# A change to a kernel

A Trainium2 kernel in Tile. Each change is traced through the code before it is run; then its result is given, and at the end why.

## The inputs

From the reference program:

~~~python
kernel_name = 'mk_adj_ffn_d1_adj_256_a23c91'
def setup_inputs(seed: int = 0):
    np.random.seed(seed)
    _w = jnp.asarray
    def _rec_inputs():
        import jax
        import jax.numpy as jnp
        _gk = jax.random.key(seed)
        x = -0.000929 + 1 * jax.random.normal(jax.random.fold_in(_gk, 1), (4096, 256), jnp.float32)
        _w = (1.0 + jnp.arange(4096, dtype=jnp.float32)) ** -0.5
        _w = _w / _w.mean()
        _pij = jnp.clip(0.0078125 * _w[:, None] * _w[None, :], 0.0, 1.0)
        _a = jax.random.uniform(jax.random.fold_in(_gk, 2), (4096, 4096)) < _pij
        adj = _a.astype(jnp.int32)
        return x, adj
    x, adj = _rec_inputs()
    def _L0_gnn_setup():
        import jax, jax.numpy as jnp
        import numpy as np
        N, IN_DIM, OUT_DIM, HEADS = (4096, 256, 256, 4)
        HEAD_DIM = OUT_DIM // HEADS
        NEG_INF = -9000000000000000.0
        LN_EPS = 1e-05
        key = jax.random.key(seed)
        ks = jax.random.split(key, 8)
        x = jax.random.normal(ks[0], (N, IN_DIM), dtype=jnp.float32)
        adj = jax.random.randint(ks[1], (N, N), 0, 2, dtype=jnp.int32)
        W = jax.random.normal(ks[2], (HEADS, IN_DIM, HEAD_DIM), dtype=jnp.float32) * (1.0 / np.sqrt(IN_DIM))
        a1 = jax.random.normal(ks[3], (HEADS, HEAD_DIM), dtype=jnp.float32) * (1.0 / np.sqrt(2 * HEAD_DIM))
        a2 = jax.random.normal(ks[4], (HEADS, HEAD_DIM), dtype=jnp.float32) * (1.0 / np.sqrt(2 * HEAD_DIM))
        Wr = jax.random.normal(ks[5], (IN_DIM, OUT_DIM), dtype=jnp.float32) * (1.0 / np.sqrt(IN_DIM))
        br = jax.random.normal(ks[6], (OUT_DIM,), dtype=jnp.float32) * 0.01
        gamma = jnp.ones((OUT_DIM,), dtype=jnp.float32)
        beta = jnp.zeros((OUT_DIM,), dtype=jnp.float32)
        return {'x': x, 'adj': adj, 'W': W, 'a1': a1, 'a2': a2, 'Wr': Wr, 'br': br, 'gamma': gamma, 'beta': beta}
    _L0_gnn_all = _L0_gnn_setup()
    _L0_gnn_in = {k: v for k, v in _L0_gnn_all.items() if k in ('W', 'a1', 'a2', 'Wr', 'br', 'gamma', 'beta', )}
    del _L0_gnn_all
    def _L0_ffn_setup():
        import jax, jax.numpy as jnp
        import numpy as np
        TOP_K = 2
        key = jax.random.key(seed)
        ks = jax.random.split(key, 4)
        B, L, D, H, E = (8, 4096, 256, 1024, 8)
        s = 0.02
        return {'x': jax.random.normal(ks[0], (B, L, D), jnp.float32), 'Wg': jax.random.normal(ks[1], (D, E), jnp.float32) * s, 'bg': jnp.zeros((E,), jnp.float32), 'W1': jax.random.normal(ks[2], (E, D, H), jnp.float32) * s, 'b1': jnp.zeros((E, H), jnp.float32), 'W2': jax.random.normal(ks[3], (E, H, D), jnp.float32) * s, 'b2': jnp.zeros((E, D), jnp.float32)}
    _L0_ffn_all = _L0_ffn_setup()
    _L0_ffn_in = {k: v for k, v in _L0_ffn_all.items() if k in ('Wg', 'bg', 'W1', 'b1', 'W2', 'b2', )}
    del _L0_ffn_all
    return {
        "x": x,
        "adj": adj,
        "L0_gnn_W": _L0_gnn_in["W"],
        "L0_gnn_a1": _L0_gnn_in["a1"],
        "L0_gnn_a2": _L0_gnn_in["a2"],
        "L0_gnn_Wr": _L0_gnn_in["Wr"],
        "L0_gnn_br": _L0_gnn_in["br"],
        "L0_gnn_gamma": _L0_gnn_in["gamma"],
        "L0_gnn_beta": _L0_gnn_in["beta"],
        "L0_ffn_Wg": _L0_ffn_in["Wg"],
        "L0_ffn_bg": _L0_ffn_in["bg"],
        "L0_ffn_W1": _L0_ffn_in["W1"],
        "L0_ffn_b1": _L0_ffn_in["b1"],
        "L0_ffn_W2": _L0_ffn_in["W2"],
        "L0_ffn_b2": _L0_ffn_in["b2"],
    }
~~~

## The kernel

This version passes the check below. Parts that the changes do not touch are left out, as marked.

~~~python
from contextlib import ExitStack
import concourse.bass as bass
import concourse.tile as tile
from concourse import bass_isa, mybir
from concourse._compat import with_exitstack
from concourse.bass import ts
from concourse.masks import make_identity
F32 = mybir.dt.float32
I32 = mybir.dt.int32
BF16 = mybir.dt.bfloat16
AF = mybir.ActivationFunctionType
OP = mybir.AluOpType
AX = mybir.AxisListType
PSUM = bass.MemoryType.PSUM
P = 128
EPS = 1e-5
SLOPE = 0.2
SPREAD = 40.0
BIG = 1e30
TINY = 1e-27
CH = P
TT = 2 * CH
WT = 3 * CH
LIST = 36 * CH
def over_partitions(vec, n):
    return bass.AP(tensor=vec.tensor, offset=vec.offset, ap=[[0, P], [1, n]])
# ... lines 27 to 46 left out
):
    nc = tc.nc
    N, D = x.shape
    H, _, K = W.shape
    E, _, F = W1.shape
    NT = N // P
    DC = D // P
    FC = F // P
    B = 512
    NB = N // B
    HB = 2
    R = HB * B
    NR = N // R
    EARLY = -(-(2 * (N - R) - E * (TT - 1)) // TT)
    LATE = (2 * N + E * (TT - 1)) // TT - EARLY
    SURE, SURE_WIDE = 14, 2
    KT = -(-N // TT)
    LAG = 6
    W_1, W_2, ID, FIRST, RW = D, D + 1, D + 2, D + 3, D + 4
    TB = B // P
    HK = H * K
    Q = 32
    const = ctx.enter_context(tc.tile_pool(name="const", bufs=1))
    small = ctx.enter_context(tc.tile_pool(name="small", bufs=3))
    ident = const.tile([P, P], F32)
    make_identity(nc, ident)
    made = nc.cur_bb.bb.instructions[-1]
    lists = nc.dram_tensor("lists", [E * LIST, RW], F32, kind="Internal").ap()
    parts = nc.dram_tensor("parts", [H, N], F32, kind="Internal").ap()
    residual = nc.dram_tensor("residual", [N, D], F32, kind="Internal").ap()
    wg = const.tile([P, DC, Q], F32)
    nc.vector.memset(wg, 0.0)
    bgb = const.tile([P, E], F32)
    def numbers(name, shape, pattern, base=0, step=0):
        t = const.tile(shape, F32, name=name)
        with tc.issue_after(made):
            nc.gpsimd.iota(
                t, pattern=pattern, base=base, channel_multiplier=step,
                allow_small_or_imprecise_dtypes=True,
            )
        return t
# ... lines 88 to 92 left out
    before = const.tile([P, P], BF16)
    all1 = const.tile([P, P], BF16)
# ... lines 95 to 99 left out
    token16 = const.tile([P, 2], BF16)
    def made_of_numbers():
        nc.vector.tensor_scalar(before, ahead, 0.0, None, op0=OP.is_gt)
        nc.vector.tensor_copy(token16, token[:, :2])
    others = const.tile([CH, E], F32)
    def rows_of(mat, b):
        return mat[ts(b, B), :].rearrange("(t p) d -> p t d", p=P)
    def rstd_of(var, n, part=1.0):
        v = small.tile([P, n], F32, tag="v", name="v")
        nc.vector.tensor_scalar(v, var, part, EPS, op0=OP.mult, op1=OP.add)
        s = small.tile([P, n], F32, tag="s", name="s")
        nc.scalar.activation(s, v, AF.Sqrt)
        r = small.tile([P, n], F32, tag="r", name="r")
        nc.vector.reciprocal(r, s)
        q = small.tile([P, n], F32, tag="q", name="q")
# ... lines 115 to 119 left out
    def root_of(var, n, part=1.0):
        v = small.tile([P, n], F32, tag="v", name="v")
        nc.vector.tensor_scalar(v, var, part, EPS, op0=OP.mult, op1=OP.add)
        r = small.tile([P, n], F32, tag="r", name="r")
        nc.vector.tensor_scalar(
            r.bitcast(I32), v.bitcast(I32), -0.5, 1597463007.0, op0=OP.mult, op1=OP.add
        )
        q = small.tile([P, n], F32, tag="q", name="q")
        for _ in range(3):
# ... lines 129 to 132 left out
    def moments(src):
        mv = small.tile([P, TB, 2], F32, tag="mv", name="mv")
        for t in range(TB):
            st = small.tile([P, 6], F32, tag="st", name="st")
            nc.vector.bn_stats(st, src[:, t, :])
            nc.vector.bn_aggr(mv[:, t, :], st)
        return mv
    def sums_of(name):
        return small.tile([P, TB], F32, tag=name, name=name)
    def spread(src, total, junk):
        off = sums_of("off")
        nc.vector.tensor_scalar(off, total, -1.0 / D, None, op0=OP.mult)
        square = sums_of("square")
        for t in range(TB):
            nc.scalar.activation(
                junk[:, t, :], src[:, t, :], AF.Square, bias=off[:, t : t + 1],
                accum_out=square[:, t : t + 1],
            )
        return off, square
    moe = ctx.enter_context(tc.tile_pool(name="moe", bufs=1))
    fin = ctx.enter_context(tc.tile_pool(name="fin", bufs=1))
    ps = ctx.enter_context(tc.tile_pool(name="ps", bufs=1, space=PSUM))
    gam = fin.tile([P, D], F32)
    bet = fin.tile([P, D], F32)
    hbar = fin.tile([P, H // 2], F32)
    home = [fin]
    def large(name):
        return home[0].tile([P, TB, D], F32, tag="large", name=name, bufs=3)
    def first_large(name):
        return fin.tile([P, TB, D], F32, tag="first", name=name, bufs=2)
    def loaded(name):
        return fin.tile([P, TB, D], F32, tag="loaded", name=name, bufs=2)
    def residuals(name):
        return fin.tile([P, TB, D], F32, tag="residual", name=name, bufs=1)
    def bank(shape, name):
        return ps.tile(shape, F32, tag="bank", name=name, bufs=3)
    tiny = fin.tile([P, 1], F32)
    nc.vector.memset(tiny, TINY)
    xr0 = moe.tile([CH, 2, RW], F32)
    w10 = moe.tile([P, DC, F], F32)
    b1r = moe.tile([E * FC, P], F32)
    bT = moe.tile([P, FC, E], F32)
    def turn_biases():
        pb = bank([P, E * FC], "pb")
        nc.tensor.transpose(pb, b1r, ident[: E * FC, : E * FC])
        nc.vector.tensor_copy(bT, pb.rearrange("p (e f) -> p f e", e=E))
    plans = [moe]
    def moe_tile(name, shape, dtype=F32):
        return plans[0].tile(shape, dtype, name=name, bufs=1)
    def tables(tag, width):
        return {
# ... lines 184 to 188 left out
            "float": moe_tile(f"float{tag}", [P, 2, width]),
            "int": moe_tile(f"int{tag}", [P, 2, width], I32),
            "past": moe_tile(f"past{tag}", [P, width, E]),
            "parts": 3 if tag == "w" else 2,
            "upto": moe_tile(f"upto{tag}", [P, E]),
        }
    def whole(name, n, least):
        more = moe_tile(f"more{name}", [P, E, KT])
        less = moe_tile(f"less{name}", [P, E])
        nc.vector.tensor_scalar(less, n, least, None, op0=OP.subtract)
        nc.vector.tensor_tensor(
            more, less.unsqueeze(2).to_broadcast([P, E, KT]),
            steps.unsqueeze(1).to_broadcast([P, E, KT]), OP.is_gt,
        )
        tiles = moe_tile(f"tiles{name}", [P, E])
        nc.vector.tensor_reduce(tiles, more, AX.X, OP.add)
        return tiles
    def plan(t, width, n, tiles, used):
# ... lines 207 to 227 left out
        )
        if used is not None:
            nc.vector.tensor_tensor(
                past, own, used.unsqueeze(1).to_broadcast(wide), OP.mult
# ... lines 232 to 247 left out
        return t
    early, rest, broad = tables("e", EARLY), {}, {}
    used = moe_tile("used", [P, E])
    count = moe_tile("count", [P, 3], I32)
    def plan_early():
        n = moe_tile("ne", [P, E])
        nc.vector.tensor_tensor(n, filled, starts, OP.subtract)
        tiles = whole("e", n, TT - 0.5)
        plan(early, EARLY, n, tiles, None)
        nc.vector.tensor_tensor(used, early["upto"], tiles, OP.subtract)
        nc.vector.tensor_scalar(used, used, -1.0, float(EARLY), op0=OP.mult, op1=OP.add)
        nc.vector.tensor_scalar(used, used, 0.0, None, op0=OP.max)
        nc.vector.tensor_tensor(used, used, tiles, OP.min)
    def plan_rest():
        plans[0] = work
        rest.update(tables("r", LATE))
        broad.update(tables("w", E))
        n = moe_tile("nr", [P, E])
# ... lines 266 to 270 left out
        tiles = whole("r", left, 0.0)
# ... lines 272 to 274 left out
        nc.vector.tensor_scalar(full, tiles, 2.0, None, op0=OP.is_ge)
        nc.vector.tensor_tensor(odd, odd, full, OP.mult)
        nc.vector.scalar_tensor_tensor(tiles, odd, -2.0, tiles, op0=OP.mult, op1=OP.add)
        plan(rest, LATE, n, tiles, used)
        nc.vector.tensor_tensor(used, used, tiles, OP.add)
        plan(broad, E, n, odd, used)
        counts = moe_tile("counts", [P, 3])
        nc.vector.tensor_copy(counts[:, 0:1], rest["upto"][:, E - 1 :])
        nc.vector.tensor_copy(counts[:, 1:2], broad["upto"][:, E - 1 :])
        more = moe_tile("more", [P, 2])
        nc.vector.tensor_scalar(more[:, 0:1], counts[:, 0:1], SURE + 0.5, None, op0=OP.is_gt)
        nc.vector.tensor_scalar(
            more[:, 1:2], counts[:, 1:2], SURE_WIDE + 0.5, None, op0=OP.is_gt
        )
        nc.vector.tensor_reduce(counts[:, 2:3], more, AX.X, OP.max)
        nc.vector.tensor_copy(count, counts)
        for t, name in (rest, "r"), (broad, "w"):
            width = t["own"].shape[1]
            spare = moe_tile(f"spare{name}", [CH, width, t["parts"]])
# ... lines 294 to 309 left out
        nc.gpsimd.memset(zeros, 0.0)
        ends = moe_tile("ends", [1, E], I32)
        nc.vector.tensor_copy(ends, filled[0:1, :])
        for e in range(E):
# ... lines 314 to 322 left out
    def after(ins, other, reason):
        tc.add_manual_dep(
            ins, other.name,
            mybir.DependencyInfo(mybir.DependencyClass.Sync, mybir.DependencyReason.DATA),
            reason=reason,
        )
    last = [None]
    def queue(ins):
        if last[0] is not None:
            tc.add_manual_dep(
                ins.ins, last[0],
                mybir.DependencyInfo(
                    mybir.DependencyClass.NoSync, mybir.DependencyReason.DATA
                ),
                reason="the order of the tiles in TensorE",
            )
        last[0] = ins.ins.name
    ordered = [False]
    def order_of(ins):
        if ordered[0]:
            queue(ins)
    why = "the table holds nothing else"
    def entry(t, row, i, top):
        return nc.values_load(
            t["int"][0:1, row, i : i + 1], engines=[mybir.EngineType.SP],
            min_val=0, max_val=top, skip_runtime_bounds_check_because=why,
        )
    def load_rows_of(t, i, xr):
        rows = t["parts"] * CH
        first = entry(t, 1, i, E * LIST - WT)
        ins = nc.sync.dma_start(
            xr, lists[bass.ds(first, rows), :].rearrange("(c p) d -> p c d", p=CH)
        ).ins
        for i in listed:
            after(ins, i, "rows of the tile")
    def load_first(t, i, w1):
        e = entry(t, 0, i, E - 1)
        nc.sync.dma_start(w1, W1[bass.ds(e, 1)].rearrange("o (c p) f -> p (o c) f", p=P))
    with ExitStack() as layer:
        gat = layer.enter_context(tc.tile_pool(name="gat", bufs=1))
        wall = gat.tile([P, DC, HK + 2 * H], F32)
        wr = gat.tile([P, DC, D], F32)
        brm = gat.tile([P, D], F32)
# ... lines 366 to 376 left out
        def rest_of_loads():
            nc.gpsimd.dma_start(wg[:, :, :E], Wg.rearrange("(c p) e -> p c e", p=P))
            nc.gpsimd.dma_start(bgb, over_partitions(bg, E))
            nc.gpsimd.dma_start(gam, over_partitions(gamma, D))
            nc.gpsimd.dma_start(bet, over_partitions(beta, D))
            nc.gpsimd.dma_start(b1r, b1.rearrange("e (c p) -> (e c) p", p=P))
        all1f = gat.tile([P, P], F32)
        nc.vector.memset(all1f, 1.0)
        limit = gat.tile([P, H], F32)
        flag = gat.tile([P, 1], I32)
        def scores_weights():
# ... lines 388 to 396 left out
            sq = gat.tile([P, DC, H], F32)
            nc.vector.tensor_tensor(sq, wall[:, :, HK : HK + H], wall[:, :, HK : HK + H], OP.mult)
            pl = bank([P, H], "plim")
            for c in range(DC):
                nc.tensor.matmul(pl, all1f, sq[:, c, :], start=(c == 0), stop=(c == DC - 1))
            r, v = root_of(pl, H, 1.01 * D)
            nc.vector.tensor_tensor(limit, v, r, OP.mult)
            wide = gat.tile([P, 1], F32)
            nc.vector.tensor_reduce(wide, limit, AX.X, OP.max)
            nc.vector.tensor_scalar(flag, wide, 0.5 * SPREAD, None, op0=OP.is_gt)
        er0 = gat.tile([P, H, R], F32)
        er1 = gat.tile([P, H, R], F32)
        first_masks = er1[:, :2].rearrange("p h r -> p (h r)").bitcast(BF16)
        first_masks = first_masks.rearrange("p (t r) -> p t r", t=TB)
        ha = gat.tile([P, NT, HK], F32)
        unit = gat.tile([P, NT, H, HB + 1], F32)
        nc.gpsimd.memset(unit, 0.0)
        sums = gat.tile([P, DC, NB], F32)
        eb = gat.tile([P, NT, H], F32)
        acc = [
            [
                ps.tile([P, B], F32, tag=f"acc{half}{i}", name=f"acc{half}{i}")
# ... lines 419 to 422 left out
        den = ps.tile([P, B], F32, tag="den")
        nc.vector.memset(den, 0.0)
        turned = {}
        def norm_block(b):
            xb = loaded("xb")
            if b == 0:
                for t in range(TB):
                    nc.sync.dma_start(xb[:, t, :], x[ts(t, P), :])
            else:
                nc.sync.dma_start(xb, rows_of(x, b))
            mv = moments(xb)
            r, _ = root_of(mv[:, :, 1], TB)
            if b == 0:
                off = sums_of("off")
                step.append(nc.vector.scalar_tensor_tensor(
                    off, mv[:, :, 0], -1.0, r, op0=OP.mult, op1=OP.mult
                ).ins)
            pt = [bank([P, B], f"pt{c}") for c in range(DC)]
            for t in range(TB):
                xn = fin.tile([P, D], F32, tag="xn", name="xn", bufs=2)
                if b == 0:
# ... lines 444 to 446 left out
                    )
                else:
                    nc.vector.tensor_scalar(
                        xn, xb[:, t, :], mv[:, t, 0:1], r[:, t : t + 1],
                        op0=OP.subtract, op1=OP.mult,
                    )
                for c in range(DC):
                    nc.tensor.transpose(pt[c][:, ts(t, P)], xn[:, ts(c, P)], ident)
            xT = (first_large if b < 2 else large)("xT")
            xT = xT.rearrange("p t d -> p (t d)").rearrange("p (c i) -> p c i", c=DC)
            for c in range(DC):
# ... lines 458 to 461 left out
        def project_block(b, apart):
            xT = turned[b]
            sc = small.tile([P, TB, 2 * H], F32, tag="sc", name="sc")
# ... lines 465 to 469 left out
            for t in range(TB):
                ph = bank([P, HK + 2 * H], "ph")
                for c in range(DC):
                    nc.tensor.matmul(
                        ph, xT[:, c, ts(t, P)], wall[:, c, :],
                        start=(c == 0), stop=(c == DC - 1),
                    )
                mine = ha[:, b * TB + t, :].rearrange("p (h k) -> p h k", h=H)
                h4 = ph[:, :HK].rearrange("p (h k) -> p h k", h=H)
                if apart:
# ... lines 480 to 487 left out
                    nc.vector.tensor_tensor(
                        mine, h4, ed.unsqueeze(2).to_broadcast([P, H, K]), OP.mult
                    )
                else:
                    nc.vector.tensor_copy(sc[:, t, :], ph[:, HK:])
                    nc.scalar.copy(mine, h4)
                if t % 2 == 0:
                    pr = bank([P, 2, D], "pr")
                for c in range(DC):
                    nc.tensor.matmul(
# ... lines 498 to 506 left out
            part = small.tile([P, H, TB], F32, tag="part", name="part")
            turn = part.rearrange("p h t -> p t h")
            if apart:
                nc.scalar.activation(eb[:, here, :], cols, AF.Exp, scale=1.0 - SLOPE)
                nc.vector.tensor_scalar(turn, rows, 0.0, None, op0=OP.max)
                nc.scalar.activation(part, part, AF.Exp, scale=SLOPE - 1.0)
            else:
                nc.vector.tensor_copy(eb[:, here, :], cols)
                nc.vector.tensor_copy(turn, rows)
            store_parts(b, part, nc.scalar if b == 1 else nc.gpsimd)
        def project_first():
            sc = small.tile([P, TB, 2 * H], F32, tag="sc", name="sc")
# ... lines 519 to 530 left out
            part = small.tile([P, H, TB], F32, tag="part", name="part")
# ... lines 532 to 538 left out
            nc.scalar.activation(eb[:, :TB, :], cols, AF.Exp, scale=1.0 - SLOPE)
            step.append(stored)
            for t in range(TB):
                ins = nc.vector.tensor_tensor(
# ... lines 543 to 545 left out
                ).ins
            step.append(ins)
        def residual_first():
            rb = residuals("rb")
            for t in range(0, TB, 2):
                pr = bank([P, 2, D], "pr")
                for k in range(2):
                    for c in range(DC):
# ... lines 554 to 561 left out
        def store_parts(b, part, queue_of):
            pp = bank([H * TB, P], "pp")
            nc.tensor.transpose(pp, part.rearrange("p h t -> p (h t)"), ident)
            sp = small.tile([H * TB, P], F32, tag="sp", name="sp")
            nc.scalar.copy(sp, pp)
            return queue_of.dma_start(
                parts[:, ts(b, B)].rearrange("h (t p) -> h t p", p=P),
                sp,
            ).ins
        def load_rows(er, b, n, queue_of):
            src = parts[:, b * B : (b + n) * B]
            queue_of.dma_start(
                er,
                bass.AP(
                    tensor=src.tensor, offset=src.offset, ap=[[0, P], [N, H], [1, n * B]]
                ),
            )
        def mean_of_h():
            xm = small.tile([P, DC], F32, tag="xm", name="xm", bufs=1)
            nc.vector.tensor_reduce(xm, sums, AX.X, OP.add)
            nc.vector.tensor_scalar(xm, xm, 1.0 / N, None, op0=OP.mult)
            pm = bank([P, H // 2], "pm")
            for i in range(H // 2):
                for c in range(DC):
                    nc.tensor.matmul(
                        pm[:, i : i + 1], wall[:, c, ts(i, P)], xm[:, c : c + 1],
                        start=(c == 0), stop=(c == DC - 1),
                    )
            nc.vector.tensor_scalar(hbar, pm, TINY, None, op0=OP.mult)
        def load_adj(pool, rows, j, n, bufs):
            at = pool.tile([P, n, len(rows)], I32, tag="adj", name="adj", bufs=bufs)
            nc.sync.dma_start(
                at,
                adjT[j * P : (j + n) * P, rows.start : rows.stop].rearrange(
                    "(t p) i -> p t i", p=P
                ),
            )
            return at
        def sum_rows(w, j, halves):
            for half in halves:
                for h in (1, 0, 3, 2):
                    queue(nc.tensor.matmul(
                        acc[half][h // 2][ts(h % 2, K), :], ha[:, j, ts(h, K)], w[half][h],
                        start=(j == 0), stop=(j == NT - 1),
                    ))
        def sum_weights(w, j, halves):
            for half in halves:
                for h in reversed(range(H)):
                    queue(nc.tensor.matmul(
                        den[h * Q : h * Q + HB, :],
                        unit[:, j, h, 1 - half : 1 - half + HB], w[half][h],
                        start=(j == 0 and half == 0), stop=(j == NT - 1 and half == HB - 1),
                    ))
        def attend(w, j, halves):
            for add in (sum_rows, sum_weights) if j % 2 == 0 else (sum_weights, sum_rows):
                add(w, j, halves)
        def route_block(b, y, total, junk):
            off, square = spread(y, total, junk)
            yield
            r = rstd_of(square, TB, 1.0 / D)
            nc.vector.tensor_tensor(off, off, r, OP.mult)
            xe = fin.tile([P, TB, RW], F32, tag="xe", name="xe", bufs=2)
            for t in range(TB):
# ... lines 625 to 627 left out
                )
            yield
            yield from route_rows(b, xe)
        def route_rows(b, xe):
            xT = large("xT").rearrange("p t d -> p (t d)").rearrange("p (c i) -> p c i", c=DC)
            for c in range(DC):
                pt = bank([P, B], "ptx")
                for t in range(TB):
                    order_of(nc.tensor.transpose(pt[:, ts(t, P)], xe[:, t, ts(c, P)], ident))
                nc.scalar.copy(xT[:, c, :], pt)
            yield
            pl = bank([P, P], "pl")
            for c in range(DC):
                for t in range(TB):
# ... lines 642 to 645 left out
            lT = small.tile([P, P], F32, tag="lT", name="lT", bufs=2)
            nc.scalar.copy(lT, pl)
            if ordered[0]:
                yield
            pg = bank([P, TB, Q], "pg")
            order_of(nc.tensor.transpose(pg.rearrange("p t q -> p (t q)"), lT, ident))
            full = [P, TB, E]
            lg = small.tile(full, F32, tag="lg", name="lg")
# ... lines 654 to 656 left out
            if not ordered[0]:
                yield
            oh = small.tile([P, 2, TB, E], F32, tag="oh", name="oh")
            m = small.tile([P, 2, TB], F32, tag="mm", name="mm")
            for k in range(2):
# ... lines 662 to 667 left out
                f = small.tile([P, TB], F32, tag="first", name="first")
# ... lines 669 to 677 left out
            d = small.tile([P, TB], F32, tag="d", name="d")
            nc.vector.tensor_tensor(d, m[:, 1, :], m[:, 0, :], OP.subtract)
            th = small.tile([P, TB], F32, tag="th", name="th")
            nc.scalar.activation(th, d, AF.Tanh, scale=0.5)
            p1 = small.tile([P, TB], F32, tag="p1", name="p1")
# ... lines 683 to 687 left out
            )
            yield
            on = small.tile([P, TB + 1, E], BF16, tag="on", name="on")
            nc.vector.tensor_tensor(on[:, :TB], oh[:, 0], oh[:, 1], OP.add)
            nc.vector.memset(on[:, TB], 0.0)
            pk = bank([P, TB + 1, E], "pk")
            order_of(nc.tensor.matmul(pk, before, on, start=True, stop=False))
            for t in range(TB):
                order_of(nc.tensor.matmul(
                    pk[:, t + 1 :, :], all1,
                    on[:, t : t + 1, :].to_broadcast([P, TB - t, E]),
                    start=False, stop=(t == TB - 1),
                ))
            rank = small.tile(full, F32, tag="rank", name="rank")
# ... lines 702 to 708 left out
            pos = small.tile([P, 2, TB], F32, tag="pos", name="pos")
            nc.vector.tensor_reduce(pos, oh, AX.X, OP.add)
            at = small.tile([P, 2, TB], I32, tag="at", name="at")
            nc.vector.tensor_copy(at, pos)
            if b == 0:
                missed = small.tile([P, 2, E], F32, tag="missed", name="missed", bufs=1)
# ... lines 715 to 724 left out
                )
                po = bank([CH, E], "po")
                hit = home[0].tile([P, 2, E, CH], BF16, tag="large", name="hit", bufs=3)
                for t in range(2):
# ... lines 729 to 732 left out
                for e in range(E):
                    for t in range(2):
                        nc.tensor.matmul(
                            po[:, e : e + 1], hit[:, t, e, :], token16[:, t : t + 1],
                            start=(t == 0), stop=(t == 1),
                        )
                nc.vector.tensor_copy(others, po)
            for t in range(TB):
                for k in range(2):
# ... lines 742 to 745 left out
                    for i in listed:
                        tc.declare_no_dep(ins, i.name, reason="other places of the lists")
                    listed.append(ins)
        def finish_blocks(a):
            u = fin.tile([P, HB, H // 2, B], F32, tag="u", name="u", bufs=1)
            ud = fin.tile([P, B], F32, tag="ud", name="ud", bufs=1)
            for half in range(HB):
                for i in range(H // 2):
                    nc.scalar.activation(
                        u[:, half, i], acc[half][i], AF.Identity, bias=hbar[:, i : i + 1]
                    )
            nc.scalar.activation(ud, den, AF.Identity, bias=tiny)
            yield
            pd = bank([P, TB, H, Q], "pd")
            for t in range(TB):
                nc.tensor.transpose(
                    pd[:, t].rearrange("p h q -> p (h q)"), ud[:, ts(t, P)], ident
                )
            z = small.tile([P, TB, H, HB], F32, tag="z", name="z")
            nc.vector.reciprocal(z, pd[:, :, :, :HB])
            yield
            for half in range(HB):
                yield from finish_block(a * HB + half, u[:, half], z[:, :, :, half])
        def finish_block(b, u, z):
            xb = loaded("xf")
# ... lines 771 to 775 left out
            for t in range(TB):
                if t % 2 == 0:
                    pt = bank([P, 2, HK], "ptr")
                for i in range(H // 2):
                    nc.tensor.transpose(pt[:, t % 2, ts(i, P)], u[:, i, ts(t, P)], ident)
# ... lines 781 to 785 left out
                if t % 2:
                    yield
            m = large("m")
            nc.scalar.activation(m, y, AF.Relu, scale=-1.0)
            nc.scalar.activation(m, m, AF.Exp, scale=-1.0)
            yield
            nc.vector.scalar_tensor_tensor(y, y, 0.0, m, op0=OP.max, op1=OP.add)
            total = sums_of("total")
# ... lines 794 to 798 left out
            off, square = spread(y, total, m)
            yield
            r = rstd_of(square, TB, 1.0 / D)
            for t in range(TB):
                nc.vector.scalar_tensor_tensor(
                    y[:, t, :], y[:, t, :], off[:, t : t + 1], gam, op0=OP.add, op1=OP.mult
                )
            yield
            total = sums_of("total")
            for t in range(TB):
# ... lines 809 to 812 left out
            nc.gpsimd.dma_start(rows_of(out, b), y)
            yield from route_block(b, y, total, m)
        def loads_of(b, room):
            xb, rb = loaded("xf"), room("rb")
            nc.sync.dma_start(rb, rows_of(residual, b))
            nc.sync.dma_start(xb, rows_of(x, b))
            return xb, rb
        def sums_out():
            u = fin.tile([P, HB, H // 2, B], F32, tag="u", name="u", bufs=1)
            ud = fin.tile([P, B], F32, tag="ud", name="ud", bufs=1)
            for half in range(HB):
                nc.scalar.activation(
                    u[:, half, 0], acc[half][0], AF.Identity, bias=hbar[:, 0:1]
                )
                nc.vector.tensor_scalar(
                    u[:, half, 1], acc[half][1], hbar[:, 1:2], None, op0=OP.add
                )
            nc.scalar.activation(ud, den, AF.Identity, bias=tiny)
            return u, ud
        def turn_sums(ud):
            pd = bank([P, TB, H, Q], "pd")
            for t in range(TB):
                queue(nc.tensor.transpose(
                    pd[:, t].rearrange("p h q -> p (h q)"), ud[:, ts(t, P)], ident
                ))
            z = small.tile([P, TB, H, HB], F32, tag="z", name="z")
            nc.vector.reciprocal(z, pd[:, :, :, :HB])
            return z
        def last_block(b, u, z, given):
            xb, rb = given
            y = large("y")
            for t in range(0, TB, 2):
                pt = bank([P, 2, HK], "ptr")
                for k in range(2):
                    for i in range(H // 2):
# ... lines 848 to 878 left out
            xe = fin.tile([P, TB, RW], F32, tag="xe", name="xe", bufs=2)
# ... lines 880 to 884 left out
            for _ in range(4):
                yield
            yield from route_rows(b, xe)
        def first_tile():
            plan_early()
            load_rows_of(early, 0, xr0)
            load_first(early, 0, w10)
        def fresh():
            last[0] = None
            listed.clear()
        def load_mask(a, j, am=None):
            at = load_adj(gat, range(a * R, (a + 1) * R), j, 1, 3)
            if am is None:
                am = gat.tile([P, R], BF16, tag="am", name="am", bufs=3)
            nc.scalar.activation(am, at[:, 0], AF.Relu)
            nc.scalar.activation(am, am, AF.Sign)
            return am
        warm = gat.tile([P, 1], F32)
# ... lines 903 to 923 left out
        with tc.If(general > 0) as chosen:
            with tc.tile_pool(name="gen", bufs=2) as work:
                home[0] = work
                full = [P, H, B]
                for b in range(NB):
                    if b > 1:
                        norm_block(b)
                    project_block(b, False)
                mean_of_h()
                for b in range(NB):
                    mine = range(b * B, (b + 1) * B)
                    rows, top = er0[:, :, :B], er0[:, :, B:]
                    load_rows(rows, b, 1, nc.scalar)
                    nc.vector.memset(top, -BIG)
                    for j in range(NT):
                        if j % 2 == 0:
                            at = load_adj(work, mine, j, 2, 2)
                        off = work.tile([P, B], F32, tag="off", name="off")
                        nc.vector.tensor_scalar(
# ... lines 943 to 947 left out
                                op0=OP.add, op1=OP.max,
                            )
                    mx = er1[:, :, :B]
                    nc.gpsimd.partition_all_reduce(mx, top, P, bass_isa.ReduceOp.max)
                    nc.vector.tensor_tensor(mx, mx, rows, OP.add)
                    nc.vector.scalar_tensor_tensor(
                        mx, mx, SLOPE, mx, op0=OP.mult, op1=OP.max
                    )
                    for j in range(NT):
                        if j % 2 == 0:
                            at = load_adj(work, mine, j, 2, 2)
                        off = work.tile([P, B], F32, tag="off", name="off")
                        nc.vector.tensor_scalar(
                            off, at[:, j % 2, :], 0.0, -BIG, op0=OP.is_le, op1=OP.mult
                        )
                        w = work.tile(full, F32, tag="w", name="w", bufs=2)
                        for h in range(H):
                            nc.vector.tensor_scalar(
                                w[:, h, :], rows[:, h, :], eb[:, j, h : h + 1], None,
                                op0=OP.add,
                            )
                        nc.vector.scalar_tensor_tensor(
                            w, w, SLOPE, w, op0=OP.mult, op1=OP.max
                        )
                        nc.vector.tensor_tensor(w, w, mx, OP.subtract)
                        nc.vector.tensor_tensor(
                            w, w, off.unsqueeze(1).to_broadcast(full), OP.add
                        )
                        nc.scalar.activation(w, w, AF.Exp)
                        attend({b % HB: [w[:, h, :] for h in range(H)]}, j, [b % HB])
                    if b % HB == HB - 1 and b + 1 < NB:
                        for _ in finish_blocks(b // HB):
                            pass
                turn_biases()
                first_tile()
                home[0] = fin
        fresh()
        with chosen.Else():
            with tc.tile_pool(name="sep", bufs=2) as work:
                def weigh(er, am, j, halves):
                    here = slice(halves[0] * B, (halves[-1] + 1) * B)
                    w = [[] for half in range(HB)]
                    for h in range(H):
                        wh = work.tile([P, R], F32, tag="w", name="w", bufs=10)
                        nc.vector.scalar_tensor_tensor(
                            wh[:, here], er[:, h, here], eb[:, j, h : h + 1], am[:, here],
                            op0=OP.max, op1=OP.mult,
                        )
                        for half in range(HB):
                            w[half].append(wh[:, ts(half, B)])
                    return w
                both = list(range(HB))
                turn_biases()
                ers = [er0, er1]
                er = er0
                pending = None
                for a in range(NR):
                    later = None
                    for j in range(NT):
                        if a == 0 and j % TB == 0 and j // TB + 2 < NB:
                            norm_block(j // TB + 2)
                        if a == 0 and j < TB:
                            am = first_masks[:, j]
                            if j > 1:
                                load_mask(a, j, am)
                            attend(weigh(er, am, j, [0]), j, [0])
                            if j == TB - 1:
                                project_block(1, True)
                                load_rows(er[:, :, B:], 1, 1, nc.sync)
                                for i in range(TB):
                                    attend(weigh(er, first_masks[:, i], i, [1]), i, [1])
                            continue
                        if a == 0 and j % TB == 0 and j // TB + 1 < NB:
                            project_block(j // TB + 1, True)
                        attend(weigh(er, load_mask(a, j), j, both), j, both)
                        if pending and j:
                            next(pending, None)
                            if j % 2 and a + 1 == NR:
                                next(pending, None)
                        if a + 1 == NR and j == 29:
                            first_tile()
                        if j == 20 and a + 1 < NR:
                            later = ers[(a + 1) % 2]
                            load_rows(later, (a + 1) * HB, HB, nc.scalar)
                    if a == 0:
                        mean_of_h()
                    er = later
                    if a + 1 < NR:
                        pending = finish_blocks(a)
                        next(pending)
    work = ctx.enter_context(tc.tile_pool(name="ffn", bufs=2))
    early_rows = [xr0]
    def fetch(t, i):
        nch = t["parts"]
        if t is early:
            xr = early_rows[i]
        else:
            xr = work.tile([CH, t["parts"], RW], F32, tag="xr", name="xr")
            load_rows_of(t, i, xr)
        if t is early and i == 0:
            w1 = w10
        else:
            w1 = work.tile([P, DC, F], F32, tag="w1", name="w1")
            load_first(t, i, w1)
        e = entry(t, 0, i, E - 1)
        w2 = work.tile([P, FC, D], F32, tag="w2", name="w2")
        nc.sync.dma_start(w2, W2[bass.ds(e, 1)].rearrange("o (c p) d -> p (o c) d", p=P))
        b2b = work.tile([CH, D], F32, tag="b2b", name="b2b")
        nc.sync.dma_start(b2b, b2[bass.ds(e, 1)].to_broadcast([CH, D]))
        job = {"t": t, "i": i, "xr": xr, "w1": w1, "w2": w2, "nch": nch, "b2b": b2b}
        job["into"] = out[: N - R] if t is early else out
        return job
    given_out = []
    def prepare(job):
        t, i, xr, nch = job["t"], job["i"], job["xr"], job["nch"]
        spread = [P, FC, E]
        bo = work.tile(spread, F32, tag="bo", name="bo")
        nc.vector.tensor_tensor(
            bo, bT, t["own"][:, i, :].unsqueeze(1).to_broadcast(spread), OP.mult
        )
        bias = work.tile([P, FC], F32, tag="bias", name="bias", bufs=3)
        nc.vector.tensor_reduce(bias, bo, AX.X, OP.add)
        ids = work.tile([CH, nch], I32, tag="ids", name="ids", bufs=EARLY + LAG)
        if t is early:
            nc.vector.tensor_copy(ids, xr[:, :, ID])
        else:
            no = work.tile([CH, nch], F32, tag="no", name="no")
            nc.vector.scalar_tensor_tensor(
                no, inside[:, :nch], t["rows"][:CH, i : i + 1], t["spare"][:, i, :],
                op0=OP.is_ge, op1=OP.mult,
            )
            nc.vector.tensor_tensor(ids, no, xr[:, :, ID], OP.add)
        mark = t["mark"][:CH, i : i + 1]
        one = work.tile([CH, nch], F32, tag="one", name="one")
        nc.vector.scalar_tensor_tensor(
            one, xr[:, :, FIRST], mark, xr[:, :, W_1], op0=OP.is_equal, op1=OP.mult
        )
        share = work.tile([CH, nch], F32, tag="share", name="share", bufs=EARLY + LAG)
        nc.vector.scalar_tensor_tensor(
            share, xr[:, :, FIRST], mark, xr[:, :, W_2], op0=OP.not_equal, op1=OP.mult
        )
        nc.vector.tensor_tensor(share, share, one, OP.add)
        job.update(bias=bias, ids=ids, share=share)
    def turn(job):
        xr, nch = job["xr"], job["nch"]
        if given_out:
            with tc.issue_after(given_out[-1]):
                prepare(job)
        else:
            prepare(job)
        xT = work.tile([P, DC, nch * CH], F32, tag="xT", name="xT")
        for c in range(DC):
            pt = bank([P, nch * CH], "pt")
            for k in range(nch):
                order_of(nc.tensor.transpose(pt[:, ts(k, CH)], xr[:, k, ts(c, P)], ident))
            if c % 2 == 0 or (ordered[0] and given_out):
                nc.scalar.copy(xT[:, c, :], pt)
            else:
                nc.vector.tensor_copy(xT[:, c, :], pt)
        return xT
    turns = [0]
    def up(job, xT):
        nch = job["nch"]
        hT = work.tile([P, FC, nch * CH], F32, tag="hT", name="hT")
        for f in range(FC):
            tag = ("acc00", "acc01", "acc10")[turns[0] % 3]
            ph = ps.tile([P, nch * CH], F32, tag=tag, name="ph")
            turns[0] += 1
            for c in range(DC):
                order_of(nc.tensor.matmul(
                    ph, job["w1"][:, c, ts(f, P)], xT[:, c, :],
                    start=(c == 0), stop=(c == DC - 1),
                ))
            nc.scalar.activation(hT[:, f, :], ph, AF.Gelu, bias=job["bias"][:, f : f + 1])
        return hT
    rounds = [0]
    def down(job, hT):
        w2, ids, share, nch, b2b = (job[k] for k in ("w2", "ids", "share", "nch", "b2b"))
        b2s = []
        for k in range(nch):
            b2s.append(work.tile([CH, D], F32, tag="b2s", name="b2s", bufs=4))
            nc.scalar.activation(b2s[k], b2b, AF.Identity, scale=share[:, k : k + 1])
        for k in range(nch):
            po = ps.tile([CH, D], F32, tag=("acc11", "den")[rounds[0] % 2], name="po")
            rounds[0] += 1
            for f in range(FC):
                order_of(nc.tensor.matmul(
                    po, hT[:, f, ts(k, CH)], w2[:, f, :], start=(f == 0), stop=(f == FC - 1)
                ))
            o = work.tile([CH, D], F32, tag="o", name="o", bufs=2 * LAG)
            given_out.append(nc.vector.scalar_tensor_tensor(
                o, po, share[:, k : k + 1], b2s[k], op0=OP.mult, op1=OP.add
            ).ins)
            nc.gpsimd.indirect_dma_start(
                job["into"], bass.IndirectOffsetOnAxis(ap=ids[:, k : k + 1], axis=0), o, None,
                compute_op=OP.add,
            )
    fresh()
    ordered[0] = True
    u, ud = sums_out()
    b0 = (NR - 1) * HB
    begun = []
    def between(n):
        if n == 0:
            begun.append(turn_sums(ud))
        for half in range(HB):
            if n == 2 * half:
                begun.append(last_block(
                    b0 + half, u[:, half], begun[0][:, :, :, half], given[half],
                ))
            if n >= 2 * half and ordered[0]:
                if next(begun[1 + half], "end") == "end" and half == HB - 1:
                    ordered[0] = False
                    plan_rest()
    todo = [(early, i) for i in range(EARLY)]
    todo += [(broad, i) for i in range(SURE_WIDE)] + [(rest, i) for i in range(SURE)]
    jobs = [fetch(*todo[0])]
    given = []
    for i in range(1, EARLY):
        xr = work.tile([CH, 2, RW], F32, tag="early", name="early", bufs=EARLY - 1)
        load_rows_of(early, i, xr)
        early_rows.append(xr)
        if i in (1, 4):
            jobs.append(fetch(*todo[len(jobs)]))
        if i in (1, 2):
            given.append(loads_of(b0 + i - 1, (residuals, large)[i - 1]))
    job = jobs[0]
    xT = turn(job)
    for i in range(len(todo)):
        if i + 1 == len(jobs) and i + 1 < len(todo):
            jobs.append(fetch(*todo[i + 1]))
        nxt = jobs[i + 1] if i + 1 < len(todo) else None
        hT = up(job, xT)
        between(2 * i)
        if nxt:
            xT = turn(nxt)
        down(job, hT)
        between(2 * i + 1)
        job = nxt
    def held(k, top):
        return nc.values_load(
            count[0:1, k : k + 1], min_val=0, max_val=top,
            skip_runtime_bounds_check_because="no lists make more tiles",
        )
    further = held(2, 1)
    with tc.If(further > 0):
        for k, t, least, top in (0, rest, SURE, LATE), (1, broad, SURE_WIDE, E):
            tiles = held(k, top)
            with ExitStack() as nest:
                for i in range(least, top):
                    nest.enter_context(tc.If(tiles > i))
                    given_out.clear()
                    job = fetch(t, i)
                    down(job, up(job, turn(job)))
_INS = [
    "x", "adj", "L0_gnn_W", "L0_gnn_a1", "L0_gnn_a2", "L0_gnn_Wr", "L0_gnn_br",
    "L0_gnn_gamma", "L0_gnn_beta", "L0_ffn_Wg", "L0_ffn_bg", "L0_ffn_W1", "L0_ffn_b1",
    "L0_ffn_W2", "L0_ffn_b2",
]
def kernel(**inputs):
    import numpy as np
    import concourse.bacc as bacc
    from concourse.bass_utils import run_bass_kernel_spmd
    nc = bacc.Bacc("TRN2", target_bir_lowering=False, num_devices=1)
    arrays, args = {}, []
    for name in _INS:
        a = np.asarray(inputs[name])
        a = np.ascontiguousarray(a.T if name == "adj" else a)
        arrays[f"in_{name}"] = a
        args.append(
            nc.dram_tensor(f"in_{name}", a.shape, mybir.dt.from_np(a.dtype), kind="ExternalInput").ap()
        )
    args.append(nc.dram_tensor("out_0", inputs["x"].shape, F32, kind="ExternalOutput").ap())
    with tile.TileContext(nc) as tc:
        gat_then_moe(tc, *args)
    r = run_bass_kernel_spmd(nc, [arrays], core_ids=[0])
    return r.results[0]["out_0"]
~~~

## The check

Each version is built for the chip and then run in the instruction-level simulator with its race detector on. The run must end, and the outputs must be finite and agree with the reference within bounds. A version can fail by a data race, a semaphore race, a deadlock, NaN or inf, wrong values, a read of memory that it has not written, or a refusal by the build. The simulator fills memory that was never written with NaN and refuses most reads of bytes that still belong to an earlier tile. Tile gives a tile its slot at its first write; tiles of one tag take their slots in the order in which the code first writes them, while other ready work may be reordered; a deadlock over slots is found when the kernel is built.

## Change 1, to the kernel above

~~~diff
--- before.py
+++ after.py
@@ -1120,7 +1120,7 @@
                 ))
             nc.scalar.activation(hT[:, f, :], ph, AF.Gelu, bias=job["bias"][:, f : f + 1])
         return hT
-    rounds = [0]
+    rounds, optional = [0], [False]
     def down(job, hT):
         w2, ids, share, nch, b2b = (job[k] for k in ("w2", "ids", "share", "nch", "b2b"))
         b2s = []
@@ -1128,12 +1128,17 @@
             b2s.append(work.tile([CH, D], F32, tag="b2s", name="b2s", bufs=4))
             nc.scalar.activation(b2s[k], b2b, AF.Identity, scale=share[:, k : k + 1])
         for k in range(nch):
-            po = ps.tile([CH, D], F32, tag=("acc11", "den")[rounds[0] % 2], name="po")
+            if optional[0]:
+                po = bank([CH, D], "po")
+            else:
+                po = ps.tile([CH, D], F32, tag=("acc11", "den")[rounds[0] % 2], name="po")
             rounds[0] += 1
             for f in range(FC):
                 order_of(nc.tensor.matmul(
                     po, hT[:, f, ts(k, CH)], w2[:, f, :], start=(f == 0), stop=(f == FC - 1)
                 ))
+            if k + 1 == nch:
+                yield
             o = work.tile([CH, D], F32, tag="o", name="o", bufs=2 * LAG)
             given_out.append(nc.vector.scalar_tensor_tensor(
                 o, po, share[:, k : k + 1], b2s[k], op0=OP.mult, op1=OP.add
@@ -1181,7 +1186,10 @@
         between(2 * i)
         if nxt:
             xT = turn(nxt)
-        down(job, hT)
+        giving = down(job, hT)
+        next(giving)
+        if nxt:
+            next(giving, None)
         between(2 * i + 1)
         job = nxt
     def held(k, top):
@@ -1189,6 +1197,7 @@
             count[0:1, k : k + 1], min_val=0, max_val=top,
             skip_runtime_bounds_check_because="no lists make more tiles",
         )
+    optional[0] = True
     further = held(2, 1)
     with tc.If(further > 0):
         for k, t, least, top in (0, rest, SURE, LATE), (1, broad, SURE_WIDE, E):
@@ -1198,7 +1207,9 @@
                     nest.enter_context(tc.If(tiles > i))
                     given_out.clear()
                     job = fetch(t, i)
-                    down(job, up(job, turn(job)))
+                    for _ in down(job, up(job, turn(job))):
+                        pass
+    next(giving, None)
 _INS = [
     "x", "adj", "L0_gnn_W", "L0_gnn_a1", "L0_gnn_a2", "L0_gnn_Wr", "L0_gnn_br",
     "L0_gnn_gamma", "L0_gnn_beta", "L0_ffn_Wg", "L0_ffn_bg", "L0_ffn_W1", "L0_ffn_b1",
~~~

### Trace

1. The hunks in order.
- `rounds, optional = [0], [False]`: adds a Python flag beside the PSUM tag counter.
- In `down`, `po` comes either from `bank` (tag "bank", bufs=3) or from tags "acc11"/"den". A `yield` is added before the evacuation of the last `k`, so `down` is now a generator. Tiles involved: `po`, `share`, `b2s[k]`, `ids`, `o`.
- Main loop: one `next(giving)`, and a second one only if `nxt`.
- `optional[0] = True` before `held(2, 1)`.
- In the nested Ifs, a `for` loop exhausts `down`. After the outer If comes `next(giving, None)`.

2. Constants. N=4096, B=512, R=1024, TT=256, E=8. `EARLY` = ceil((6144-2040)/256) = ceil(4104/256) = 17. `LATE` = 10232//256 - 17 = 39 - 17 = 22. `todo` has 17 + 2 + 14 = 33 jobs. Optional jobs are rest 14..21 (8) and broad 2..7 (6).

3. Does a generator body fail to run anywhere? `down` has two callers. In the main loop `next(giving)` runs `b2s`, then `k=0` with its evacuation, then the `k=1` matmuls up to the `yield`. The `if k + 1 == nch` test fires exactly once. With `nxt` set, `next(giving, None)` runs the STT, the `indirect_dma_start` and the end. Nothing is written between the two calls, so for i=0..31 the issued instructions match the old ones. For broad jobs (`nch`=3), k=0 and k=1 evacuate first and k=2 after the yield. The count closes.

4. Trip i=32, the last, is a rest job with `parts` = 2. `nxt` is None, so the generator stops with `po` for k=1 full. Then come `between(65)`, the flag, `held`, and the If. `between(65)` acts only while `ordered[0]` holds, or at n=0, 2. `plan_rest()` is reached where `ordered[0]` becomes False, and it must precede the fetch of `(broad, 0)` at todo index 17; the diff moves none of this. `giving` still names the job-32 generator after the loop, since the If body uses `for _ in down(...)` without rebinding it. So `next(giving, None)` adds the missing 128 rows exactly once. No contribution is dropped or doubled.

5. Which buffers stay live across the If? `po` (acc11 or den), `share`, `ids` and `b2s[1]` of job 32. `o` is not written yet, so it holds no slot.

6. Could an optional job take the live `po` bank? `optional[0]` is True before the If is traced, so optional `po` uses tag "bank". `up` uses acc00, acc01 and acc10 only. Neither acc11 nor den is requested again. PSUM is still 3 bank slots + 4 acc + 1 den = 8 banks. Shape [128, 256] F32 is 1 KiB, inside one 2 KiB bank. Each chain begins with `start=(f == 0)`, and the Trainium skill's PSUM page says that this flag clears the written-bits over the bank and quadrants being written; each `po` has its own bank, so the pending sum is out of reach. Closed.

7. Can "bank" with three slots stall in an optional job? `turn` takes two `pt` in turn, each copied out by ScalarE or VectorE. Then `po` for k=0,1(,2): each is filled by 8 matmuls and read by its STT, and in the optional loop the generator is exhausted. No bank tile is retained from before the If: `sums_out` and `turn_sums` results are long consumed, and the last `turn` copied its `pt` tiles. The request order is matched by reads written right behind. Closed.

8. `b2s`, bufs=4, is the tight tag. Job 32 writes two; b2s[0] is read before the yield, b2s[1] only after the If. Inside, a rest job writes two before its `k` loop, a broad job three. With one slot held, three remain. A rest job needs 2 and a broad job 3, so both fit; the following job's first `b2s` waits for STTs already written earlier, none of which waits for the pending STT. Broad is exact: 1 held + 3 = 4. Would a strict rotation of slots break this? After three new tiles the rotation would come round to the held slot and wait on an instruction after the If, which is a deadlock. The scheduler is described as allocating slots from a pool of free ones, not by rotation, so any released slot serves. That closes it on the described allocator, with this the place of least margin.

9. `share` and `ids` have bufs = 17 + 6 = 23. Even counting all 14 optional jobs plus the held one gives 15, under 23. `o` has bufs = 12, and the late `o` takes a slot released by an earlier DMA. `hT`, `xT`, `w1`, `w2` and `xr` of job 32 have their last reads before the yield or in `prepare`, so bufs=2 stays fully available. `b2b` of job 32 is read only by the `b2s` activations, also before the yield.

10. `given_out`. It is cleared in each optional job, so `turn` there calls `prepare` directly. The late generator appends after the If and nobody reads the list later. In the main loop `turn(nxt)` sees `given_out[-1]` from a completed evacuation, as before.

11. Accumulation into `out`. The last chunk's `indirect_dma_start` now follows those of the If. The Trainium skill's DMA page warns that an accumulate reads its destination and writes later, so another access in between is lost unless the earlier semaphore is awaited. Here all jobs from the early ones on target `out` or its slice, and Tile records write-after-write dependencies on it; the printed lines put no `declare_no_dep` on these DMAs (that call concerns `listed`). The late DMA therefore waits on earlier ones, whether or not the If ran. Addition order changes only rounding. Duplicate indices inside one DMA are unaffected, as each DMA is still the same 128 rows of one `ids` column.

12. Does reading after a conditional make a wait that may never be met? The late STT needs `po` and `share` (written before the If), `b2s[1]` (before the If) and a free `o` slot, possibly last used inside. Tile owns the semaphores around an If without an Else. The kernel already carries on at length after the general/Else pair with tiles such as `acc` made before it. Nothing inside the nested Ifs waits on the late STT, given step 8.

13. Operand legality. The optional STT reads one PSUM tensor (`po`) and SBUF `b2s`, as before; the Trainium skill's PSUM page permits at most one PSUM tensor input. The output is SBUF F32. No new operand kinds, and SBUF use does not grow.

14. Weighing. No value is lost, no bank is shared with the pending sum, and DMA order follows dependencies. The riskiest new access is the read of job 32's `b2s[1]` after the If, closed by `bufs=4` against one held plus at most three per job, with free-slot allocation. If allocation were rotational, the build would report a slot deadlock; that is the leading alternative. The forecast is a pass.

Verdict before the run: it passes the check (chance of passing: 77 in 100).

### Result

The version deadlocked.

~~~text
DeadlockException: Deadlock detected!
Tile b2s_18908 (needed by I-18827, BassTileConditionalBlock from kernel.py::1202) is waiting for a slot of tag 'b2s' (without tag= or offset=, a tile's tag is its name) of pool 'ffn' (bufs=4); only 1 of that tag's slots is held (by b2s_18795), but this control-flow block can't start until as many are free as its body uses.
If the tiles on a line above must be live at the same time, raise bufs= for their tag or give some of them another tag.
  line 1232, in kernel: with tile.TileContext(nc) as tc:
~~~

## Trying a fix

The message says that a conditional block needs `b2s_18908` and cannot start: `b2s_18795` holds one of four slots of tag 'b2s', and the body uses more than the three left. The outer `with tc.If(further > 0):` holds 8 rest jobs with 2 such tiles and 6 broad jobs with 3, 34 in all, enough to use every slot. As many slots as the body uses, here all four, must be free together before the block, so step 8's count per job does not apply. The added `yield` and the final `next(giving, None)` leave job 32's `b2s[1]` unread until after the block; neither can go first. That tile needs a slot outside the body's tags. `fin`'s tag "xn" has two [P, D] slots, idle after `norm_block`. Raising `bufs=` may only let the body use more.

~~~diff
--- before.py
+++ after.py
@@ -1126,5 +1126,8 @@
         b2s = []
         for k in range(nch):
-            b2s.append(work.tile([CH, D], F32, tag="b2s", name="b2s", bufs=4))
+            if optional[0] or k + 1 < nch:
+                b2s.append(work.tile([CH, D], F32, tag="b2s", name="b2s", bufs=4))
+            else:
+                b2s.append(fin.tile([CH, D], F32, tag="xn", name="b2l", bufs=2))
             nc.scalar.activation(b2s[k], b2b, AF.Identity, scale=share[:, k : k + 1])
         for k in range(nch):
~~~

Job 32's pending tile now sits in tag "xn", which the block never requests, so all four "b2s" slots are free for it. Each main job takes one "xn" slot and no space is added. `share` and `ids` also stay held, but the body makes 14 of each and 22 of 23 slots remain; the pending `po` is outside "bank". The remaining risk is a second fault, in how those two tags are counted or in the read after the block. Chance of passing: 82 in 100.

The patched version passed the check.

The patched version passed: with the pending tile in "xn", the block gets its slots, and the carried `share` and `ids` do not stop it. The patch cures the fault for the check and keeps the late read; it was not run on a chip. Raising `bufs=` was not tried. Main jobs now share two "xn" slots for each last chunk. Whether left-out lines also use "xn" after `norm_block` is not shown; the block's own code, which is printed, does not. `share` and `ids` stay in tags that the body uses; more optional jobs could bring the fault there.

## Why change 1 failed

The rule comes from the message: a control-flow block "can't start until as many are free as its body uses". The demand is met as a whole, before entry, so a slot that the body needs cannot be returned in time when its releasing read has to stay behind the block. Here that read also makes the first write of the late `o`, which comes after the body's tiles of tag "o". Before the change, `down(job, hT)` wrote every read before the If, so no `b2s` slot had to stay held across it.

On a chip. The build stops while the instructions are being ordered, so no program exists and nothing reaches a chip.

The trace in hindsight. Step 8 picked the right tag and the right held tile, then closed with "any released slot serves" and "1 held + 3 = 4". That assumed slots are granted tile by tile inside the If, with a need equal to one job's live tiles. Counting the whole body's requests, up to `bufs`, would have shown the conflict.

Step 12 leaned on step 8 with "Nothing inside the nested Ifs waits on the late STT". The block itself waits on it. Its precedent of the tiles `acc`, made before an earlier If, does not help: the body there uses them, but does not need new slots of their tags while their release is written behind it.

Step 14 repeated the closure of step 8, "one held plus at most three per job". It named a slot deadlock as the leading alternative, but tied it to rotation of slots, which the message does not mention.

To carry over. When a change moves the last read of a tile that the body does not use past a Tile `If`, and that read has to stay behind the block, check each tag the tile shares with the body: the new slots the whole body needs, over all its jobs and up to `bufs`, must be free at entry with the carried tile still held.
